# A change to a kernel

A Trainium2 kernel in raw Bass. Each change is traced through the code before it is run; then its result is given, and at the end why.

## The kernel

This version passes the check below. Parts that the changes do not touch are left out, as marked.

~~~python
import concourse.bass as bass
from concourse import mybir
from contextlib import ExitStack, contextmanager
import numpy as np
P=128
F32=mybir.dt.float32; F16=mybir.dt.float16; BF16=mybir.dt.bfloat16; U32=mybir.dt.uint32
ALU = mybir.AluOpType
ACT = mybir.ActivationFunctionType
X_AX=mybir.AxisListType.X
NB,T,D,NH=8,512,256,256
C=16
I=128; NE=16; NX=NE+1
HEADS,DH,PM=16,64,4
# ... lines 14 to 17 left out
RANK=8
# ... lines 19 to 21 left out
CPG=EGRP*P
NGRP=EDGES//CPG
PRE=4
BPI_ATT=2
def loop(nc, eng, n):
    return nc.Fori(0,n,engines=bass.OrderedEngineSet([eng.engine]),hint_back_edge=True)
@contextmanager
def semaphores(nc, stage):
    taken=[]
    def take(name):
        taken.append(nc.alloc_semaphore(name=stage+name))
        return taken[-1]
    yield take
    nc.clear_and_free_semaphores(taken)
    nc.all_engine_barrier()
# ... lines 37 to 41 left out
            def _(pool):
                nc.gpsimd.memset(ident[:,:],0.0).then_inc(s,1)
                pool.wait_ge(s,1)
                nc.gpsimd.affine_select(out=ident[:,:],in_=ident[:,:],compare_op=ALU.not_equal,fill=1.0,base=0,pattern=[[-1,P]],channel_multiplier=1).then_inc(s,1)
                pool.wait_ge(s,2)
def dense_stage(nc, XT, HT, x, xT, condT, wT_in, h0T, loads):
    with ExitStack() as ctx:
        sb=lambda n,s,d=F32: ctx.enter_context(nc.sbuf_tensor("mod_"+n,s,d))
        sem=ctx.enter_context(semaphores(nc,"mod_"))
# ... lines 51 to 53 left out
        block=ctx.enter_context(nc.Block())
        @block.sync
        def _(sp):
            ctx.enter_context(nc.allow_non_contiguous_dma(reason="a few small vectors"))
            sp.dma_start(h0T[:,:,:],condT).then_inc(h_in,16)
            sp.dma_start(W[:,:,:],wT_in.rearrange("(k p) o -> p k o",p=P)).then_inc(w_in,16)
            for b in range(NB):
                if b>=2: sp.wait_ge(mixed,b-1)
                sp.dma_start(xn[:,b%2],x[b].rearrange("(k i h) f -> i k (h f)",k=2,h=2)).then_inc(x_in[b%2],16)
            sp.dma_start(XT[:,:,:,:],xT).then_inc(xt_in,16)
            for dst,src in loads: sp.dma_start(dst,src).then_inc(rest_in,16)
            sp.wait_ge(xt_in,16); sp.wait_ge(rest_in,16*len(loads))
        @block.gpsimd
        def _(pool):
            nc.gpsimd.memset(ones[:,:],1.0).then_inc(const,1)
            nc.gpsimd.memset(eps[:,:],1e-8).then_inc(const,1)
# ... lines 70 to 87 left out
        def _(act):
            act.wait_ge(const,2)
            for b in range(NB):
                act.wait_ge(summed,b+1)
                if b: act.wait_ge(inverted,b)
                nc.scalar.activation(rt[:,:],ps_n[:,0:D],ACT.Sqrt,bias=eps[:,0:1]).then_inc(rooted,1)
# ... lines 94 to 107 left out
def nystrom_stage(nc, HT, wqkv, out_w, out_b, conv, xg, ident, taps_dram):
    with ExitStack() as ctx:
        sb=lambda n,s,d=F32: ctx.enter_context(nc.sbuf_tensor("lm_"+n,s,d))
# ... lines 111 to 121 left out
            def _(pool):
                nc.gpsimd.memset(line[:,:],0.0).then_inc(zeroed,1)
                nc.gpsimd.memset(one[:,:],1.0).then_inc(const,1)
                nc.gpsimd.memset(qbd[:,:,:,:],0.0).then_inc(const,1)
                nc.gpsimd.memset(klbd[:,:,:],0.0).then_inc(const,1)
                nc.gpsimd.memset(bd[:,:],0.0).then_inc(const,1)
                nc.gpsimd.memset(A2b[:,:,:],0.0).then_inc(const,1)
                pool.wait_ge(const,5)
                for h in range(2): nc.gpsimd.memset(bd[h*DH:(h+1)*DH,h*DH:(h+1)*DH],1.0).then_inc(const,1)
            @block.sync
            def _(sp):
                sp.wait_ge(zeroed,1)
                sp.dma_start(line[:,P-1:P-1+TAPS],conv).then_inc(conv_in,16)
                sp.wait_ge(conv_in,16)
                sp.dma_start(taps_dram,line[:,:].rearrange("h (a l) -> h a l",a=1).broadcast_to([LH,P,P-1+WIN])).then_inc(line_out,16)
                sp.wait_ge(line_out,16)
                L=P-1+WIN
                sp.dma_start(taps[:,:,:],bass.AP(taps_dram.tensor,P-1,[[L-1,P],[P*L,LH],[1,WIN]])).then_inc(taps_in,16)
                sp.wait_ge(taps_in,16)
# ... lines 141 to 143 left out
                def step(i):
                    c_[0]+=1; i.then_inc(dv,1); dve.wait_ge(dv,c_[0])
# ... lines 146 to 256 left out
            dv,ac,st=[sem2(n) for n in ("dv","ac","st")]
# ... lines 258 to 298 left out
                def step(i):
                    c_[0]+=1; i.then_inc(dv,1); dve.wait_ge(dv,c_[0])
# ... lines 301 to 324 left out
            def _(act):
                for it in range(PINV):
                    act.wait_ge(st,2+5*it+5)
                    nc.scalar.activation(f(zt),ps[2][:,:],ACT.Copy,scale=0.25).then_inc(ac,1)
                act.wait_ge(st,2+5*PINV+2)
                nc.scalar.activation(o[:,:,:],po[:,:,:],ACT.Copy).then_inc(ac,1)
def adjacency_stage(nc, XT, HT, xg, rows_in, cols_in, vals_in, wq_w, wk_w, wv_w, wv_b, cols_dram):
    I32=mybir.dt.int32
    with ExitStack() as ctx:
        sb=lambda n,s,d=F32: ctx.enter_context(nc.sbuf_tensor("adj_"+n,s,d))
        sem=ctx.enter_context(semaphores(nc,"adj_"))
        ones=sb("ones",[P,P]); alpha=sb("alpha",[P,T]); wv=sb("wv",[P,2,D]); bv=sb("bv",[P,2])
# ... lines 337 to 385 left out
                def step(i):
                    c_[0]+=1; i.then_inc(dvp,1); dve.wait_ge(dvp,c_[0])
# ... lines 388 to 473 left out
        value,xled,sigd,squared,diffed,moved,mixed,doubled,enced=[sem(n) for n in "value,xled,sigd,squared,diffed,moved,mixed,doubled,enced".split(",")]
        xl=sb("xl",[P,2,2,T]); sg=sb("sg",[P,2,2,T]); en=sb("en",[P,2,2,T]); df=sb("df",[P,2,2,T])
        ps_v=ctx.enter_context(nc.psum_tensor("adj_v",[P,2,2,512],F32))
        block=ctx.enter_context(nc.Block())
        @block.tensor
        def _(pe):
            with pe.Fori(0,NB//2) as it:
                for s in range(2):
                    b=it*2+s
                    pe.wait_ge(xled,b-1) if s else pe.wait_ge(xled,it*2)
                    for o in range(2):
                        for k in range(2): i=nc.tensor.matmul(ps_v[:,s,o,:],wv[:,k,o*P:(o+1)*P],HT[:,k,bass.ds(b,1),:].rearrange("p a t -> p (a t)"),start=(k==0),stop=(k==1))
                    i.then_inc(value,1)
# ... lines 487 to 502 left out
        def _(act):
            with act.Fori(0,NB//2) as it:
                for s in range(2):
                    b=it*2+s
                    act.wait_ge(xled,b+1)
                    act.wait_ge(moved,b-1) if s else act.wait_ge(moved,it*2)
                    nc.scalar.activation(sg[:,s],xl[:,s],ACT.Sigmoid,scale=-1.0).then_inc(sigd,1)
                    act.wait_ge(sigd,b+1)
                    nc.scalar.activation(sg[:,s],sg[:,s],ACT.Square).then_inc(squared,1)
        @block.gpsimd
        def _(pool):
            with pool.Fori(0,NB//2) as it:
                for s in range(2):
                    b=it*2+s
                    pool.wait_ge(mixed,b-1) if s else pool.wait_ge(mixed,it*2)
                    pool.sem_inc(passed,1)
                    nc.gpsimd.tensor_tensor(en[:,s],HT[:,:,bass.ds(b,1),:].rearrange("p k a t -> p k (a t)"),xg[:,:,:],ALU.add).then_inc(enced,1)
                    pool.wait_ge(enced,b+1)
                    pool.wait_ge(xled,b+1)
                    pool.wait_ge(doubled,b-1) if s else pool.wait_ge(doubled,it*2)
                    pool.sem_inc(passed,1)
                    nc.gpsimd.tensor_tensor(df[:,s],xl[:,s],en[:,s],ALU.subtract).then_inc(diffed,1)
# ... lines 525 to 531 stand in the diff
        banks=ctx.enter_context(nc.psum_tensor("banks",[P,2,3,512],F32))
        xs=sb("xs",[P,2,2,2,C,NB],F16)
        wxp=sb("wxp",[P,2,2,1024],F16); whp=sb("whp",[P,2,2,1024],F16); bp=sb("bp",[P,1024],F16); bhi=sb("bhi",[1,1024],F16)
# ... lines 535 to 542 left out
        ones=sb("ones_rows",[P,C//2*NB],F16)
        x_staged=sem("x_staged"); x_hi=sem("x_hi"); cell_cleared=sem("cell_cleared"); zeroed=sem("zeroed"); zeros=sb("zeros",[P,C,NB]); x_fp32=sem("x_fp32"); xf=sb("xf",[P,2,C,NB]); split=sem("split"); hi_ready=sem("hi_ready"); wsplit=sem("wsplit"); h0split=sem("h0split"); x_projected=sem("x_projected")
        ig_ready=sem("ig_ready"); f_ready=sem("f_ready"); o_ready=sem("o_ready")
        ig_tanh=sem("ig_tanh"); f_sig=sem("f_sig")
        gain_ready=sem("gain_ready"); cell_ready=sem("cell_ready"); tanh_ready=sem("tanh_ready"); h_ready=sem("h_ready")
# ... lines 548 to 558 stand in the diff
            nc.gpsimd.memset(bp[:,:],0.0).then_inc(init,1)
            nc.gpsimd.memset(zeros[:,:,:],0.0).then_inc(zeroed,1)
            pool.wait_ge(zeroed,1)
            pool.sem_inc(hist_saved,4)
            def stage(buf,first,before):
                for k in range(2):
                    nc.gpsimd.tensor_copy(xf[:,k], XT[:,k,:,bass.ds(first,C)].rearrange("p b s -> p s b")).then_inc(x_fp32,1)
# ... lines 566 to 568 left out
                    nc.gpsimd.tensor_tensor(xs[:,buf,1,k], xf[:,k], xs[:,buf,0,k], ALU.subtract).then_inc(x_staged,1)
            stage(0,0,0)
            stage(1,C,2)
            with loop(nc,pool,NIT) as it:
                for st in range(2):
# ... lines 574 to 576 left out
                    for u in range(2):
                        nc.gpsimd.tensor_copy(HT[:,u,:,bass.ds(it*2*C+st*C,C)].rearrange("p b t -> p t b"), hist[:,u,st*C:(st+1)*C,:]).then_inc(hist_saved,1)
        @block.tensor
        def _(pe):
            def project(st,half,bank,n):
                col=column(bank,n); steps=slice(half*HALF,(half+1)*HALF); out=gate_bank(st,bank)[:,n,steps]
                nc.tensor.matmul(out, bp[:,col:col+128], ones[:,:], start=(half==0 and n==0),stop=False,skip_group_check=True)
                for k in range(2):
                    for wpart,xpart in ((0,0),(1,0),(0,1)):
# ... lines 586 to 597 stand in the diff
                        col=column(bank,n); out=gate_bank(st,bank)[:,n,cs]
                        for wpart,hpart in (((0,0),(1,0)) if hi else ((0,1),)):
                            last=nc.tensor.matmul(out, whp[:,wpart,k,col:col+128], hp[:,k,hpart], start=False,stop=True,skip_group_check=True)
                return last
# ... lines 602 to 607 stand in the diff
                    recur(st,cs,IG,False).then_inc(ig_ready,1)
                    recur(st,cs,F,True)
                    recur(st,cs,F,False).then_inc(f_ready,1)
                    recur(st,cs,O,True)
                    recur(st,cs,O,False).then_inc(o_ready,1)
# ... lines 613 to 620 stand in the diff
                    st,cs=divmod(s,C)
                    act.wait_ge(ig_ready, it*2*C+s+1)
                    nc.scalar.activation(ig[:,:,:].rearrange("p g (u b) -> p (g u) b",u=2), gate_bank(st,0)[:,:,cs], ACT.Tanh, scale=0.5).then_inc(ig_tanh,1)
# ... lines 624 to 626 left out
                    nc.scalar.activation(og[:,:,:], gate_bank(st,2)[:,:,cs], ACT.Sigmoid)
                    act.wait_ge(cell_ready, it*2*C+s+1)
# ... lines 629 to 643 stand in the diff
                nc.vector.tensor_tensor(hp[:,k,1],h0T[:,k],hp[:,k,0],ALU.subtract).then_inc(h0split,1)
            nc.vector.memset(carry[:,:],0.0).then_inc(cell_cleared,1)
            nc.vector.memset(keep[:,:,:],0.0).then_inc(cell_cleared,1)
            dve.wait_ge(cell_cleared,2)
            with loop(nc,dve,NIT) as it:
                for s in range(2*C):
# ... lines 650 to 656 left out
                    if s%C==0:
                        dve.wait_ge(hist_saved, it*4+2*(s//C)+2)
# ... lines 659 to 664 stand in the diff
    W_=NP_*P
    S=NP_*BPI
    QT=T//P
# ... lines 668 to 685 left out
    with ExitStack() as ctx:
        sb=lambda n,s,d=F32: ctx.enter_context(nc.sbuf_tensor(c_.name+"_"+n,s,d))
        sem=ctx.enter_context(semaphores(nc,c_.name+"_"))
        HB=c_.h_buffers
        hT=sb("hT",[P,HB,2,2,PM+T],F16)
        V=sb("V",[P,4,ROWS,2,2,DH+2],F16)
        QK=sb("QK",[P,4,2,2,PM+T],F16)
# ... lines 693 to 702 left out
        h_hi,h_ready,cleared,proj,evac,turned,summed,hi,lo,pm_kept=[sem(n) for n in "h_hi,h_ready,cleared,proj,evac,turned,summed,hi,lo,pm_kept".split(",")]
# ... lines 704 to 709 left out
        block=ctx.enter_context(nc.Block())
# ... lines 711 to 716 left out
        def _(pe):
# ... lines 718 to 788 left out
            def values(it,n,t):
# ... lines 790 to 794 left out
                for tt in ([t,QT] if rope and t==QT-1 else [t]):
                    for h in range(2):
                        for a in query_tiles(tt):
                            at=weights_at(tt,a); out=acc[:,h,a*(DH+1):(a+1)*(DH+1)]
# ... lines 799 to 1021 left out
        def _(pool):
# ... lines 1023 to 1029 left out
            def low(it,j):
                n,what=divmod(j,2)
                pool.wait_ge(hi,it*2*S+j+1)
                dst=QK[:,n%4,what,:,PM:PM+T] if what else QK[:,n%4,0,:,0:T]
# ... lines 1034 to 1059 left out
def attention_stage(nc, XT, HT, w_qkvT, w_outT, pmT, pmV, rope, ident):
    with ExitStack() as ctx:
        sb=lambda n,s,d=F32: ctx.enter_context(nc.sbuf_tensor("att_"+n,s,d))
        sem=ctx.enter_context(semaphores(nc,"att_"))
        w=sb("w",[P,2,2,3*INNER_],F16)
        wo=sb("wo",[P,PAIRS,D]); tab=sb("rope",[P,2,T]); pmk=sb("pmk",[P,PAIRS,2,PM],F16); pmv=sb("pmv",[PM,PAIRS,2,P],F16)
        after=sb("after",[P,P],BF16); ones=sb("ones",[P,P],BF16); identb=sb("identb",[P,P],BF16); identh=sb("identh",[PM,P],F16)
        with ExitStack() as c1:
            st=c1.enter_context(nc.sbuf_tensor("attw_st",[P,2,2,512],F32)); pk32=c1.enter_context(nc.sbuf_tensor("attw_pk",[P,PAIRS,PM],F32)); pv32=c1.enter_context(nc.sbuf_tensor("attw_pv",[PM,PAIRS,P],F32))
            sem1=c1.enter_context(semaphores(nc,"attw_"))
# ... lines 1070 to 1084 left out
            def _(act):
                for c in range(NCH):
                    act.wait_ge(ld[c%2],16*(c//2+1))
                    nc.scalar.activation(w[:,0,:,c*512:(c+1)*512],st[:,c%2],ACT.Copy).then_inc(hi,1)
# ... lines 1089 to 1102 left out
            def _(pool):
                n=[0]
                def step(i):
                    n[0]+=1; i.then_inc(g,1); pool.wait_ge(g,n[0])
                step(nc.gpsimd.memset(after[:,:],0.0))
                step(nc.gpsimd.affine_select(out=after[:,:],in_=after[:,:],compare_op=ALU.is_ge,fill=MASKED,base=0,pattern=[[-1,P]],channel_multiplier=1))
                step(nc.gpsimd.memset(ones[:,:],1.0))
        c=Core(); c.pairs=PAIRS; c.rope=True; c.pm=PM; c.w=w; c.wo=wo; c.tab=tab; c.pmk=pmk; c.pmv=pmv; c.after=after; c.ones=ones; c.identb=identb; c.identh=identh; c.ident=ident; c.name='att'
        c.batch_per_turn=BPI_ATT; c.h_buffers=BPI_ATT; c.w_of=lambda n: w
        attention_core(nc,XT,HT,c)
def rope_table():
    inv=np.float32(1.0)/np.power(np.float32(10000.0),np.arange(0,DH,2,dtype=np.float32)/np.float32(DH)).astype(np.float32)
    f=(np.arange(T,dtype=np.float32)[:,None]*inv[None,:]).astype(np.float32)
    f=np.repeat(f,2,axis=-1).T
# ... lines 1117 to 1123 stand in the diff
        NP0=K0//2
        gate=sb("gate",[P,NB,NP0]); idx=sb("idx",[1,NB*K0],I32); bias=sb("bias",[P,NB,3,NP0]); wo=sb("wo",[P,NP0,D]); bo_s=sb("bo",[P,2])
        identb=sb("identb",[P,P],BF16); ones=sb("ones",[P,P],BF16); gated_bias=sb("gated_bias",[P,NB,NP0])
        with ExitStack() as c1:
            sb1=lambda n,s,d=F32: c1.enter_context(nc.sbuf_tensor("pick_"+n,s,d))
            sem=c1.enter_context(semaphores(nc,"pick_"))
            wr=sb1("wr",[P,2,H0]); brs=sb1("br",[1,H0]); one=sb1("one",[1,NB]); hm=sb1("hm",[P,2,NB]); lg=sb1("lg",[NB,H0]); heads_i=sb1("heads_i",[P,NB*K0,H0],I32); heads=sb1("heads",[P,NB*K0,H0]); idb=sb1("idb",[P,NB*K0],I32); idf=sb1("idf",[P,NB*K0]); is_head=sb1("is_head",[P,NB*K0,H0]); term=sb1("term",[P,3,NB*K0,H0]); bt=sb1("bt",[P,3,H0]); sc=sb1("sc",[NB,8]); dist=sb1("dist",[NB,H0]); top=sb1("top",[NB,8]); ti=sb1("ti",[NB,8],U32); e4=sb1("e4",[NB,K0]); g=sb1("g",[NB,K0])
            pl=c1.enter_context(nc.psum_tensor("pick_l",[P,512],F32))
            ld,ldb,ids,mean,lgd,dv,ex,den,wr_out,picked,bl,e0s,all_biases,spread=[sem(n) for n in "ld,ldb,ids,mean,lgd,dv,ex,den,wr_out,picked,bl,e0s,all_biases,spread".split(",")]
            block=c1.enter_context(nc.Block())
            @block.sync
            def _(sp):
# ... lines 1136 to 1139 left out
                sp.dma_start(bo_s[:,:],bo.rearrange("(k p) -> p k",p=P)).then_inc(ldb,16)
                for q,src in enumerate((bq,bk,bv)):
                    for h in range(2): sp.dma_start(bt[h*DH:(h+1)*DH,q],src.rearrange("(n d) -> d n",d=DH)).then_inc(all_biases,16)
                sp.wait_ge(dv,8)
                sp.dma_start(i_dram,ti[:,0:K0].bitcast(I32)).then_inc(wr_out,16)
                sp.wait_ge(dv,12)
                sp.dma_start(g_dram,g[:,:]).then_inc(wr_out,16)
                sp.wait_ge(wr_out,32)
                sp.dma_start(idx[:,:],i_dram.rearrange("(a b) k -> a (b k)",a=1)).then_inc(picked,16)
                for h in range(2):
                    sp.dma_start(gate[h*DH:(h+1)*DH,:,:],g_dram.rearrange("b (n h) -> h b n",h=2)[h:h+1].broadcast_to([DH,NB,NP0])).then_inc(bl,16)
# ... lines 1151 to 1157 stand in the diff
                nc.gpsimd.memset(ones[:,:],1.0).then_inc(ids,1)
                nc.gpsimd.iota(heads_i[:,:,:],pattern=[[0,NB*K0],[1,H0]],base=0,channel_multiplier=0).then_inc(ids,1)
            @block.tensor
            def _(pe):
                pe.wait_ge(ld,32); pe.wait_ge(ids,1); pe.wait_ge(mean,2)
                for k in range(2): nc.tensor.matmul(pl[0:NB,0:H0],hm[:,k,:],wr[:,k,:],start=(k==0),stop=False)
                nc.tensor.matmul(pl[0:NB,0:H0],one[:,:],brs[:,:],start=False,stop=True).then_inc(lgd,1)
            @block.scalar
            def _(act):
                act.wait_ge(dv,4)
                nc.scalar.activation(dist[:,:],lg[:,:],ACT.Exp,bias=sc[:,0:1],accum_out=sc[:,1:2]).then_inc(ex,1)
                act.wait_ge(dv,9)
                nc.scalar.activation(e4[:,:],top[:,0:K0],ACT.Exp,bias=sc[:,2:3],accum_out=sc[:,3:4]).then_inc(ex,1)
                nc.scalar.activation(sc[:,4:5],sc[:,2:3],ACT.Exp).then_inc(ex,1)
# ... lines 1172 to 1174 left out
                def step(i):
                    n[0]+=1; i.then_inc(dv,1); dve.wait_ge(dv,n[0])
# ... lines 1177 to 1209 left out
        c.bo=bo_s
        c.batch_per_turn=2; c.h_buffers=2; c.w_of=lambda n: w[:,(n//NP0)%2]
        c.bias=lambda b,what,n: bias[:,bass.ds(b,1),what,n]
# ... lines 1213 to 1215 left out
        def select(nc,block,ctx_,hi):
            @block.sync
            def _(sp):
                with sp.Fori(0,NB+2) as it:
                    sp.wait_ge(c.w_ready,it)
                    for kk in range(K0):
                        r=sp.value_load(idx[0:1,bass.ds((it%NB)*K0+kk,1)],min_val=0,max_val=H0-1)
                        for q,src in enumerate((Wq,Wk,Wv)):
                            at=q*K0*DH+kk*DH
                            sp.dma_start(wst[:,:,at:at+DH],src[:,bass.ds(r*DH,DH)].rearrange("(k p) n -> p k n",p=P)).then_inc(w_loaded,16)
        c.select=select
        def high_weights(act,b,n):
            act.wait_ge(w_loaded,(b+1)*16*3*K0)
            nc.scalar.activation(c.w_of(n)[:,0],wst[:,:,:],ACT.Copy).then_inc(w_hi,1)
        def low_weights(pool,b,n):
            pool.wait_ge(w_hi,b+1)
# ... lines 1232 to 1326 stand in the diff
        block=ctx.enter_context(nc.Block())
        def at_b(X,k,it): return X[:,k,bass.ds(it,1),:].rearrange("p a t -> p (a t)")
# ... lines 1329 to 1390 left out
def expert_weights(wall,part,x,w,k):
    at={"gate":0,"up":2*I,"down":4*I}[w]+k*I
    n=D if w=="down" else I
    return wall[:,part,x,at:at+n] if isinstance(x,int) else wall[:,part,bass.ds(x,1),at:at+n].rearrange("p a n -> p (a n)")
def rnn_dispatch_stage(nc, XT, HT, Wx, Wh, bias, h0T, gate_w, gate_b, swg, swu, swd, ewg, ewu, ewd, ident, wall, tile_row, last_row, group_experts, pad, pad_row, rows_dram):
    with ExitStack() as ctx:
        sb=lambda n,s,d=F32: ctx.enter_context(nc.sbuf_tensor("rnn_"+n,s,d))
        sem=ctx.enter_context(semaphores(nc,"rnn_"))
# ... lines 1399 to 1404 left out
        wx=sb("wx",[P,2,D]); wh=sb("wh",[P,2,D]); b=sb("b",[1,D])
        xs=sb("xs",[P,2,2,2,2,C//2,NB],F16)
        xf=sb("xf",[P,2,2,C//2,NB]); zeros=sb("zeros",[P,C//2,NB])
        wxp=sb("wxp",[P,2,2,D],F16); whp=sb("whp",[P,2,2,D],F16); bp=sb("bp",[P,D],F16); bhi=sb("bhi",[1,D],F16)
# ... lines 1409 to 1416 left out
        loaded=sem("loaded"); init=sem("init"); zeroed=sem("zeroed"); wsplit=sem("wsplit"); h0split=sem("h0split")
# ... lines 1418 to 1422 left out
        tagged=[sem(f"tagged{c}") for c in range(2)]; sent=[sem(f"sent{c}") for c in range(2)]; dv=sem("dv"); first_rows=sem("first_rows"); dve_passed=sem("dve_passed"); pool_passed=sem("pool_passed")
        def pre(st,par): return banks[:,st,par,0:2*W].rearrange("p (u s b) -> p u s b",u=2,b=NB)
        def h_tile(k,sp): return hist[:,k,sp].rearrange("p b s -> p (b s)")
        base=HT[:,:,:,:].rearrange("p k b t -> p (k b t)").rearrange("p (j d) -> p j d",d=D)
        block=ctx.enter_context(nc.Block())
# ... lines 1428 to 1447 left out
        def _(pool):
# ... lines 1449 to 1455 left out
            def stage(st,half,done):
                n=0
                for par in range(2):
                    for k in range(2):
                        src=XT[:,k,:,:].rearrange("p b (s q) -> p q s b",q=2)[:,par]
# ... lines 1461 to 1534 left out
                return nc.tensor.matmul(pa,hid[:,xpart],expert_weights(wall,wpart,NE,"down",0),start=False,stop=(n==2),skip_group_check=True)
# ... lines 1536 to 1562 left out
            def step(half,cs,st,first=False):
                par=cs%2; j=cs//2
                for hpart,ready,wparts in ((0,hi_ready,(0,1)),(1,h_ready,(0,))):
                    if not (first and cs==0): pe.wait_ge(ready, half*C+cs)
                    for k in range(2):
                        for u in range(2):
                            for wpart in wparts:
                                last=nc.tensor.matmul(pre(st,par)[:,u,j], whp[:,wpart,k,u*P:u*P+P], hp[:,k,hpart], start=False,stop=True,skip_group_check=True)
                last.then_inc(pre_ready,1)
# ... lines 1572 to 1624 left out
            def step(half,cs,st):
                par=cs%2; j=cs//2
                act.wait_ge(pre_ready, half*C+cs+1)
                nc.scalar.activation(hp[:,:,0], pre(st,par)[:,:,j], ACT.Tanh).then_inc(hi_ready,1)
                nc.scalar.activation(hist[:,:,st,:,cs], pre(st,par)[:,:,j], ACT.Tanh).then_inc(h_fp32,1)
# ... lines 1630 to 1719 left out
            def step(half,cs,st):
                dve.wait_ge(h_fp32, half*C+cs+1)
                nc.vector.tensor_tensor(hp[:,:,1], hist[:,:,st,:,cs], hp[:,:,0], ALU.subtract).then_inc(h_ready,1)
# ... lines 1723 to 1793 left out
def expert_stage(nc, XT, HT, ident, wall, tile_row, last_row, group_experts, pad, pad_row, rows_dram, found_dram, out):
    NT=NB*T//P; REGION=NB*T+P; FULL=2*NT; MAXT=FULL+NE; ROW=D+2; I32=mybir.dt.int32
    base=HT[:,:,:,:].rearrange("p k b t -> p (k b t)").rearrange("p (j d) -> p j d",d=D)
    room=XT[:,:,:,:].rearrange("p k b t -> p (k b t)")
    with ExitStack() as c2:
        sb2=lambda n,s,d=F32: c2.enter_context(nc.sbuf_tensor("exp_"+n,s,d))
        sem2=c2.enter_context(semaphores(nc,"exp_"))
        G=4; NG=MAXT//G; NF=FULL//G; NC=NT//G; XB=6; YB=4
# ... lines 1802 to 1809 left out
        block=c2.enter_context(nc.Block())
        def words(g,d): return xt[:,g%XB].bitcast(d)
        @block.sync
        def _(sp):
# ... lines 1814 to 1824 left out
            for m in range(NC):
                if m>=2: sp.wait_ge(paired,m-1)
                for c in range(2):
                    at=c*NB*T+m*G*P
# ... lines 1829 to 1833 left out
        def _(pool):
            for e in range(NE):
                nc.gpsimd.indirect_dma_start(rows_dram[:,:],bass.IndirectOffsetOnAxis(pad_row[:,e:e+1],0),pad[:,e,:],None).then_inc(pads_sent,16)
            for g in range(NG):
                for i in range(G):
                    if i%2==0: pool.wait_ge(y_kept[i//2],g+1)
                    nc.gpsimd.indirect_dma_start(found_dram[:,:],bass.IndirectOffsetOnAxis(words(g,U32)[:,i,D:D+1],0),yt[:,g%YB,i],None).then_inc(scattered[g%YB],16)
# ... lines 1841 to 1873 left out
                        last=nc.tensor.matmul(pd[i//2][:,i%2],hid[:,g%2,xpart,i*P:(i+1)*P],expert_weights(wall,wpart,e,"down",0),start=(n==0 and i%2==0),stop=(n==2),skip_group_check=True)
# ... lines 1875 to 1905 left out
        def _(dve):
# ... lines 1907 to 1917 left out
            for g in range(NG):
# ... lines 1919 to 1923 left out
                nc.vector.tensor_tensor(hid[:,g%2,1],tg[:,g%2],hid[:,g%2,0],ALU.subtract).then_inc(lo,1)
                if g: keep_out(g-1)
            keep_out(NG-1)
            for m in range(NC):
                dve.wait_ge(back[m%2],32*(m//2+1))
                if m>=2: dve.wait_ge(stored[m%2],16*NB*(m//2))
# ... lines 1930 to 1949 stand in the diff
        XT=sb("XT",[P,2,NB,T]); HT=sb("HT",[P,2,NB,T]); ident=sb("ident",[P,P]); h0T=sb("h0T",[P,2,NB])
        taps_dram=nc.dram_tensor("taps_scratch",[LH,P,P-1+WIN],F32).ap(); cols_dram=nc.dram_tensor("cols_scratch",[EDGES],F16).ap()
        g_dram=nc.dram_tensor("gates_scratch",[NB,K0],F32).ap(); i_dram=nc.dram_tensor("picked_scratch",[NB,K0],mybir.dt.int32).ap()
        rows_dram=nc.dram_tensor("expert_rows_scratch",[NE*(NB*T+2*P)+2*P,D+2],mybir.dt.int32).ap(); found_dram=nc.dram_tensor("expert_found_scratch",[2*NB*T+2*NE*P,D],F32).ap()
        make_ident(nc,ident)
        with ExitStack() as c:
            sb0=lambda n,s: c.enter_context(nc.sbuf_tensor(n,s,F32))
            wqkv=sb0("lm_wqkv",[P,2,3*LI]); out_w=sb0("lm_out_w",[P,LP,D]); out_b=sb0("lm_out_b",[P,2]); xg=sb0("xg",[P,2,T])
            dense_stage(nc,XT,HT,a["x"],a["xT"],a["condT"],a["L0_cond_weightT"],h0T,[
                (wqkv[:,:,:],a["L0_attn_qkv_w"].rearrange("(k p) n -> p k n",p=P)),
                (out_w[:,:,:],a["L0_attn_out_w"].rearrange("(k p) n -> p k n",p=P)),
# ... lines 1961 to 1975 stand in the diff
        pad=sb("pad_rows",[P,NE,D+2],mybir.dt.int32); pad_row=sb("pad_row",[P,NE],U32)
        rnn_dispatch_stage(nc,XT,HT,a["L1_cond2_Wx"],a["L1_cond2_Wh"],a["L1_cond2_b"],h0T,*[a["L1_ffn_"+n] for n in ("gate_w","gate_b","shared_wg","shared_wu","shared_wd","experts_wg","experts_wu","experts_wd")],ident,wall,tile_row,last_row,group_experts,pad,pad_row,rows_dram)
        expert_stage(nc,XT,HT,ident,wall,tile_row,last_row,group_experts,pad,pad_row,rows_dram,found_dram,out)
_AS_THEY_ARE=["x","cond_1024","L0_attn_adj_cols","L0_attn_wq","L0_attn_wk","L0_attn_wv_w","L0_attn_wv_b","L0_attn_qkv_w","L0_attn_out_w","L0_attn_out_b",
    "L0_cond2_Wx","L0_cond2_Wh","L0_cond2_b","L0_ffn_Wq","L0_ffn_bq","L0_ffn_Wk","L0_ffn_bk","L0_ffn_Wv","L0_ffn_bv","L0_ffn_Wr","L0_ffn_br","L0_ffn_Wo","L0_ffn_bo",
    "L1_cond_base_down","L1_cond_ln_gamma","L1_cond_ln_beta","L1_cond_W1","L1_cond_bias1","L1_cond_W2","L1_cond_bias2","L1_attn_norm_weight",
    "L1_cond2_Wx","L1_cond2_Wh","L1_cond2_b","L1_ffn_gate_w","L1_ffn_gate_b","L1_ffn_shared_wg","L1_ffn_shared_wu","L1_ffn_shared_wd","L1_ffn_experts_wg","L1_ffn_experts_wu","L1_ffn_experts_wd"]
def kernel(**inputs):
# ... lines 1984 to 1987 left out
    given={n: _np.asarray(v) for n,v in inputs.items()}
# ... lines 1989 to 2012 left out
~~~

## The check

Each version is built for the chip and then run in the instruction-level simulator with its race detector on. The run must end, and the outputs must be finite and agree with the reference within bounds. A version can fail by a data race, a semaphore race, a deadlock, NaN or inf, wrong values, a read of memory that it has not written, or a refusal by the build. The simulator fills memory that was never written with NaN and refuses most reads of bytes that still belong to an earlier tile. The race detector takes semaphore waits and drains, with what follows from them, as order. Queue order serves between TensorE's matmuls and transposes, except in the row-tile case below; on another engine it does not order a compute instruction's write after an earlier compute instruction's read, whatever the distance. It also counts as data races, when nothing orders them, two engines on one PSUM bank and 32-partition quadrant, reads included; two matmuls from different row tiles of one tiling mode into one bank and quadrant; and two Pool instructions in which different Q7 cores both read or both write the same 16 partitions, the cores being counted from each operand's start partition. A wait on an engine's compute instruction covers its earlier compute instructions. Most reads of SBUF or PSUM bytes last written under another tensor's name are refused, padding included.

## Change 1, to the kernel above

~~~diff
--- before.py
+++ after.py
@@ -525,7 +525,7 @@
                     pool.wait_ge(moved,b+1)
                     pool.sem_inc(passed,1)
                     nc.gpsimd.tensor_tensor(df[:,s],df[:,s],en[:,s],ALU.add).then_inc(mixed,1)
-def lstm_stage(nc, XT, HT, wx, wh, bias, h0T, T=T):
+def lstm_stage(nc, XT, HT, wx, wh, bias, h0T, g, W2, ident, T=T):
     with ExitStack() as ctx:
         sb=lambda n,s,d=F32: ctx.enter_context(nc.sbuf_tensor(n,s,d))
         sem=ctx.enter_context(semaphores(nc,"lstm_"))
@@ -548,11 +548,23 @@
         hist_saved=sem("hist_saved")
         init=sem("init")
         NIT=T//(2*C); HALF=C//2
+        PIECE=P*RANK; w2=sb("gen_w2",[P,2,PIECE+RANK]); BR=NB*RANK
+        ps_w=ctx.enter_context(nc.psum_tensor("gen_ps_w",[P,512],F32)); ps_r=ctx.enter_context(nc.psum_tensor("gen_ps_r",[P,512],F32))
+        hT,b2,wT,wR=[g[n] for n in ("hT","b2","wT","wR")]
+        w2_in=sem("w2_in"); generated=sem("generated"); sp_passed=sem("sp_passed"); biased=sem("biased"); rows=sem("rows"); w_hi=sem("w_hi")
         block=ctx.enter_context(nc.Block())
         IG,F,O=[(0,n) for n in range(4)],[(1,n) for n in range(2)],[(2,n) for n in range(2)]
         TILES=IG+F+O
         def gate_bank(st,bank): return banks[:,st,bank,0:(4 if bank==0 else 2)*C*NB].rearrange("p (n s b) -> p n s b",s=C,b=NB)
         def column(bank,n): return ((0,128,768,896),(256,384),(512,640))[bank][n]
+        @block.sync
+        def _(sp):
+            with loop(nc,sp,NIT) as it:
+                sp.wait_ge(generated,it+1)
+                sp.sem_inc(sp_passed,1)
+                for k in range(2):
+                    piece=W2[k*P:(k+1)*P,:].rearrange("p (a n) -> p a n",n=PIECE)[:,bass.ds((it>>1).with_bounds(min_val=0,max_val=7),1),:].rearrange("p a n -> p (a n)")
+                    sp.dma_start(w2[:,k,bass.ds(RANK//2-(it&1)*(RANK//2),PIECE)],piece).then_inc(w2_in,16)
         @block.gpsimd
         def _(pool):
             nc.gpsimd.memset(ones[:,:],1.0).then_inc(init,1)
@@ -586,12 +598,20 @@
                         last=nc.tensor.matmul(out, wxp[:,wpart,k,col:col+128], xs[:,st,xpart,k,steps], start=False,stop=False,skip_group_check=True)
                 return last
             pe.wait_ge(init,2)
-            pe.wait_ge(wsplit,7)
-            pe.wait_ge(h0split,4)
+            pe.wait_ge(w_hi,1)
+            pe.wait_ge(wsplit,4)
             pe.wait_ge(x_staged,2)
+            pe.sem_inc(generated,1)
+            def generate(it,m):
+                r_,k=divmod(m,2)
+                w=w2[:,k,RANK//2:RANK//2+PIECE].rearrange("p (d r) -> p r d",r=RANK)[:,r_]
+                return nc.tensor.matmul(ps_w[:,bass.ds((it*(RANK//2)+r_)*NB,NB)],w,hT[:,k],start=(k==0),stop=(k==1),skip_group_check=True)
             for half in range(2):
                 for tile in TILES: last=project(0,half,*tile)
             last.then_inc(x_projected,1)
+            pe.wait_ge(w_hi,2)
+            pe.wait_ge(wsplit,5)
+            pe.wait_ge(h0split,4)
             def recur(st,cs,tiles,hi):
                 for k in range(2):
                     for bank,n in tiles:
@@ -602,6 +622,7 @@
             with loop(nc,pe,NIT) as it:
                 for s in range(2*C):
                     st,cs=divmod(s,C)
+                    if s==C: pe.wait_ge(w2_in,it*32+32)
                     pe.wait_ge(hi_ready, it*2*C+s)
                     recur(st,cs,IG,True)
                     pe.wait_ge(h_ready, it*2*C+s)
@@ -613,8 +634,16 @@
                     if cs==0: pe.wait_ge(x_staged, it*4+4+2*st)
                     last=project(1-st,cs//HALF,*TILES[cs%HALF])
                     if cs==C-1: last.then_inc(x_projected,1)
+                    if st==1 and cs%2==1: last=generate(it,cs//2)
+                    if s==2*C-1: last.then_inc(generated,1)
+            pe.wait_ge(biased,8)
+            for j,q in enumerate((0,3)):
+                for o in range(2): i=nc.tensor.transpose(ps_r[0:BR,j*D+o*P:j*D+(o+1)*P],wT[:,q,o,:],ident[:,:])
+            i.then_inc(rows,1)
         @block.scalar
         def _(act):
+            nc.scalar.activation(wxp[:,0],wx[:,:,:],ACT.Copy).then_inc(w_hi,1)
+            nc.scalar.activation(whp[:,0],wh[:,:,:],ACT.Copy).then_inc(w_hi,1)
             act.wait_ge(cell_cleared,2)
             with loop(nc,act,NIT) as it:
                 for s in range(2*C):
@@ -629,15 +658,15 @@
                     nc.scalar.activation(tc[:,:,:].rearrange("p u b -> p (u b)"), cell, ACT.Tanh, scale=0.5).then_inc(tanh_ready,1)
         @block.vector
         def _(dve):
-            for n,(src,dst) in enumerate(((wx,wxp),(wh,whp))):
-                nc.vector.tensor_copy(dst[:,0],src[:,:,:]).then_inc(wsplit,1)
-                dve.wait_ge(wsplit,2*n+1)
-                nc.vector.tensor_tensor(dst[:,1],src[:,:,:],dst[:,0],ALU.subtract).then_inc(wsplit,1)
+            dve.wait_ge(w_hi,1)
+            nc.vector.tensor_tensor(wxp[:,1],wx[:,:,:],wxp[:,0],ALU.subtract).then_inc(wsplit,1)
             dve.wait_ge(init,2)
             nc.vector.tensor_copy(bhi[0:1,:],bias[0:1,:]).then_inc(wsplit,1)
-            dve.wait_ge(wsplit,5)
+            dve.wait_ge(wsplit,2)
             nc.vector.tensor_copy(bp[0:1,:],bhi[0:1,:]).then_inc(wsplit,1)
             nc.vector.tensor_tensor(bp[32:33,:],bias[0:1,:],bhi[0:1,:],ALU.subtract).then_inc(wsplit,1)
+            dve.wait_ge(w_hi,2)
+            nc.vector.tensor_tensor(whp[:,1],wh[:,:,:],whp[:,0],ALU.subtract).then_inc(wsplit,1)
             for k in range(2):
                 nc.vector.tensor_copy(hp[:,k,0],h0T[:,k]).then_inc(h0split,1)
                 dve.wait_ge(h0split,2*k+1)
@@ -659,6 +688,13 @@
                     nc.vector.tensor_tensor(hist[:,:,s],og[:,:,:],tc[:,:,:],ALU.mult).then_inc(split,1)
                     dve.wait_ge(split,it*2*C+s+1)
                     nc.vector.tensor_tensor(hp[:,:,1],hist[:,:,s],hp[:,:,0],ALU.subtract).then_inc(h_ready,1)
+            dve.wait_ge(generated,NIT+1)
+            for q in range(4):
+                for k in range(2):
+                    at=(q*2+k)*BR
+                    nc.vector.tensor_tensor(wT[:,q,k,:].rearrange("p (b r) -> p b r",r=RANK),ps_w[:,at:at+BR].rearrange("p (r b) -> p b r",b=NB),b2[:,q,k:k+1,:].broadcast_to([P,NB,RANK]),ALU.add).then_inc(biased,1)
+            dve.wait_ge(rows,1)
+            nc.vector.tensor_copy(wR[:,:,:],ps_r[0:BR,:].rearrange("p (q d) -> p q d",q=2))
 class Core: pass
 def attention_core(nc, XT, HT, c_):
     NP_,BPI,PM,rope=c_.pairs,c_.batch_per_turn,c_.pm,c_.rope
@@ -1117,7 +1153,7 @@
     sign=np.where(np.arange(DH)%2==0,-1,1).astype(np.float32)[:,None]
     one=np.stack([np.cos(f),np.sin(f)*sign],1).astype(np.float32)
     return np.ascontiguousarray(np.concatenate([one,one],0))
-def ffn0_stage(nc, XT, HT, Wq,bq,Wk,bk,Wv,bv,Wr,br,Wo,bo, ident, g_dram, i_dram, prefetch, prefetched):
+def ffn0_stage(nc, XT, HT, Wq,bq,Wk,bk,Wv,bv,Wr,br,Wo,bo, ident, g_dram, i_dram):
     with ExitStack() as ctx:
         sb=lambda n,s,d=F32: ctx.enter_context(nc.sbuf_tensor("sel_"+n,s,d))
         I32=mybir.dt.int32
@@ -1151,7 +1187,6 @@
                 sp.dma_start(idb[:,:],i_dram.rearrange("(a b) k -> a (b k)",a=1).broadcast_to([P,NB*K0])).then_inc(spread,16)
                 sp.wait_ge(picked,16); sp.wait_ge(bl,32)
                 sp.wait_ge(ldb,32)
-                for dst,src in prefetch: sp.dma_start(dst,src).then_inc(prefetched,16)
             @block.gpsimd
             def _(pool):
                 nc.gpsimd.memset(one[:,:],1.0).then_inc(ids,1)
@@ -1232,95 +1267,12 @@
             nc.gpsimd.tensor_tensor(c.w_of(n)[:,1],wst[:,:,:],c.w_of(n)[:,0],ALU.subtract).then_inc(c.w_ready,1)
         c.high_weights=high_weights; c.low_weights=low_weights
         attention_core(nc,XT,HT,c)
-def cond1_stage(nc, XT, HT, cond, base_up_T, base_down, ln_gamma, ln_beta, W1, bias1, w2, w2_in, W2, bias2, norm_weight, ident):
+def cond1_stage(nc, XT, HT, g):
     BR=NB*RANK
     with ExitStack() as ctx:
         sb=lambda n,s,d=F32: ctx.enter_context(nc.sbuf_tensor("adapt_"+n,s,d))
         sem=ctx.enter_context(semaphores(nc,"adapt_"))
-        up=sb("up",[P,2,D]); down=sb("down",[P,2,D]); mask=sb("mask",[BR,NB]); wT=sb("wT",[P,4,2,BR]); wR=sb("wR",[BR,2,D]); nw=sb("nw",[P,2]); eps=sb("eps",[P,1]); ones=sb("ones",[P,P])
-        with ExitStack() as c1:
-            sb1=lambda n,s,d=F32: c1.enter_context(nc.sbuf_tensor("gen_"+n,s,d))
-            sem1=c1.enter_context(semaphores(nc,"gen_"))
-            w2_last=sb1("w2_last",[P,2,D*RANK]); w1=sb1("w1",[P,2,D]); b1=sb1("b1",[P,2]); b2=sb1("b2",[P,4,2,RANK]); ga=sb1("gamma",[P,2]); be=sb1("beta",[P,2])
-            c=sb1("c",[NB,D]); sq=sb1("sq",[NB,D]); st=sb1("stats",[NB,5]); cT=sb1("cT",[P,2,NB]); hT=sb1("hT",[P,2,NB])
-            ps_c=c1.enter_context(nc.psum_tensor("gen_ps_c",[P,512],F32)); ps_h=c1.enter_context(nc.psum_tensor("gen_ps_h",[P,512],F32)); ps_w=c1.enter_context(nc.psum_tensor("gen_ps_w",[P,512],F32)); ps_r=c1.enter_context(nc.psum_tensor("gen_ps_r",[P,512],F32))
-            cond_in=sem1("cond_in"); small_in=sem1("small_in"); last_in=sem1("last_in"); const=sem1("const"); dv=sem1("dv"); root=sem1("root"); turned=sem1("turned"); hid=sem1("hid"); gel=sem1("gel"); made=sem1("made"); rows=sem1("rows")
-            block=c1.enter_context(nc.Block())
-            @block.sync
-            def _(sp):
-                c1.enter_context(nc.allow_non_contiguous_dma(reason="a few small vectors"))
-                sp.dma_start(c[:,:],cond).then_inc(cond_in,16)
-                sp.dma_start(w1[:,:,:],W1.rearrange("(k p) n -> p k n",p=P)).then_inc(small_in,16)
-                sp.dma_start(w2_last[:,:,:],W2[:,3*D*RANK:].rearrange("(k p) n -> p k n",p=P)).then_inc(last_in,16)
-                for dst,src in ((b1,bias1),(ga,ln_gamma),(be,ln_beta),(nw,norm_weight)):
-                    sp.dma_start(dst[:,:],src.rearrange("(k p) -> p k",p=P)).then_inc(small_in,16)
-                for q in range(4): sp.dma_start(b2[:,q],bias2.rearrange("(q k p r) -> q p k r",q=4,k=2,r=RANK)[q]).then_inc(small_in,16)
-                sp.dma_start(up[:,:,:],base_up_T.rearrange("(k p) n -> p k n",p=P)).then_inc(small_in,16)
-                sp.dma_start(down[:,:,:],base_down.rearrange("(k p) n -> p k n",p=P)).then_inc(small_in,16)
-            @block.gpsimd
-            def _(pool):
-                nc.gpsimd.memset(ones[:,:],1.0).then_inc(const,1)
-                nc.gpsimd.memset(eps[:,:],float(np.finfo(np.float32).eps)).then_inc(const,1)
-                nc.gpsimd.memset(st[:,4:5],1e-5).then_inc(const,1)
-                nc.gpsimd.memset(mask[:,:],1.0).then_inc(const,1)
-                pool.wait_ge(const,4)
-                nc.gpsimd.affine_select(out=mask[:,:],in_=mask[:,:],compare_op=ALU.is_ge,fill=0.0,base=0,pattern=[[-RANK,NB]],channel_multiplier=1).then_inc(const,1)
-                pool.wait_ge(const,5)
-                nc.gpsimd.affine_select(out=mask[:,:],in_=mask[:,:],compare_op=ALU.is_ge,fill=0.0,base=RANK-1,pattern=[[RANK,NB]],channel_multiplier=-1).then_inc(const,1)
-            @block.vector
-            def _(dve):
-                n=[0]
-                def step(i):
-                    n[0]+=1; i.then_inc(dv,1); dve.wait_ge(dv,n[0])
-                dve.wait_ge(cond_in,16)
-                X_=mybir.AxisListType.X
-                step(nc.vector.tensor_reduce(out=st[:,0:1],in_=c[:,:],axis=X_,op=ALU.add))
-                step(nc.vector.tensor_scalar(st[:,0:1],st[:,0:1],1.0/D,None,ALU.mult))
-                step(nc.vector.tensor_scalar(c[:,:],c[:,:],st[:,0:1],None,ALU.subtract))
-                step(nc.vector.tensor_tensor(sq[:,:],c[:,:],c[:,:],ALU.mult))
-                step(nc.vector.tensor_reduce(out=st[:,1:2],in_=sq[:,:],axis=X_,op=ALU.add))
-                dve.wait_ge(root,1)
-                step(nc.vector.reciprocal(st[:,3:4],st[:,2:3]))
-                step(nc.vector.tensor_scalar(c[:,:],c[:,:],st[:,3:4],None,ALU.mult))
-                dve.wait_ge(turned,1); dve.wait_ge(small_in,16*11)
-                for k in range(2): step(nc.vector.tensor_scalar(cT[:,k],ps_c[:,k*NB:(k+1)*NB],ga[:,k:k+1],be[:,k:k+1],ALU.mult,ALU.add))
-                dve.wait_ge(made,1)
-                for q in range(4):
-                    for k in range(2):
-                        at=(q*2+k)*BR
-                        i=nc.vector.tensor_tensor(wT[:,q,k,:].rearrange("p (b r) -> p b r",r=RANK),ps_w[:,at:at+BR].rearrange("p (r b) -> p b r",b=NB),b2[:,q,k:k+1,:].broadcast_to([P,NB,RANK]),ALU.add)
-                step(i)
-                dve.wait_ge(rows,1)
-                step(nc.vector.tensor_copy(wR[:,:,:],ps_r[0:BR,:].rearrange("p (q d) -> p q d",q=2)))
-            @block.scalar
-            def _(act):
-                act.wait_ge(dv,5); act.wait_ge(const,3)
-                nc.scalar.activation(st[:,2:3],st[:,1:2],ACT.Sqrt,scale=1.0/D,bias=st[:,4:5]).then_inc(root,1)
-                act.wait_ge(hid,1)
-                for k in range(2): i=nc.scalar.activation(hT[:,k],ps_h[:,k*NB:(k+1)*NB],ACT.Gelu,bias=b1[:,k:k+1])
-                i.then_inc(gel,1)
-            @block.tensor
-            def _(pe):
-                pe.wait_ge(dv,7)
-                for k in range(2): i=nc.tensor.transpose(ps_c[:,k*NB:(k+1)*NB],c[:,k*P:(k+1)*P],ident[0:NB,0:NB])
-                i.then_inc(turned,1)
-                pe.wait_ge(dv,9)
-                for o in range(2):
-                    for k in range(2): i=nc.tensor.matmul(ps_h[:,o*NB:(o+1)*NB],w1[:,k,o*P:(o+1)*P],cT[:,k],start=(k==0),stop=(k==1))
-                i.then_inc(hid,1)
-                pe.wait_ge(gel,1)
-                pe.wait_ge(w2_in,32); pe.wait_ge(last_in,16)
-                for q in range(4):
-                    for o in range(2):
-                        for r in range(RANK):
-                            for k in range(2):
-                                at=((q*2+o)*RANK+r)*NB
-                                i=nc.tensor.matmul(ps_w[:,at:at+NB],(w2[:,k,q*D*RANK:(q+1)*D*RANK] if q<3 else w2_last[:,k]).rearrange("p (d r) -> p d r",r=RANK)[:,o*P:(o+1)*P,r],hT[:,k],start=(k==0),stop=(k==1))
-                i.then_inc(made,1)
-                pe.wait_ge(dv,10)
-                for j,q in enumerate((0,3)):
-                    for o in range(2): i=nc.tensor.transpose(ps_r[0:BR,j*D+o*P:j*D+(o+1)*P],wT[:,q,o,:],ident[:,:])
-                i.then_inc(rows,1)
+        up,down,mask,wT,wR,nw,eps,ones=[g[n] for n in "up,down,mask,wT,wR,nw,eps,ones".split(",")]
         u=sb("u",[BR,T]); v=sb("v",[BR,T]); mid=sb("mid",[P,2,T]); sq=sb("sq",[P,2,2,T]); rs=sb("rs",[P,2,T]); rr=sb("rr",[P,2,T])
         ps_u=ctx.enter_context(nc.psum_tensor("adapt_ps_u",[P,512],F32)); ps_v=ctx.enter_context(nc.psum_tensor("adapt_ps_v",[P,512],F32)); ps_m=ctx.enter_context(nc.psum_tensor("adapt_ps_m",[P,2,512],F32)); ps_o=ctx.enter_context(nc.psum_tensor("adapt_ps_o",[P,2,512],F32)); ps_n=ctx.enter_context(nc.psum_tensor("adapt_ps_n",[P,2,512],F32))
         u_done,u_kept,mid_done,gelled,v_done,v_kept,o_done,added,squared,summed,rooted,inverted,scaled=[sem(n) for n in "u_done,u_kept,mid_done,gelled,v_done,v_kept,o_done,added,squared,summed,rooted,inverted,scaled".split(",")]
@@ -1930,20 +1882,66 @@
                 nc.vector.tensor_tensor(ob[:,m%2],found[:,m%2,0],found[:,m%2,1],ALU.add).then_inc(paired,1)
                 dve.wait_ge(paired,m+1)
                 nc.vector.tensor_tensor(ob[:,m%2],ob[:,m%2],base[:,m*G:(m+1)*G],ALU.add).then_inc(summed,1)
-def load_lstm_weights(nc, wx, wh, bias, Wx, Wh, b):
+def prepare_stage(nc, wx, wh, bias, g, early, ident):
     with ExitStack() as ctx:
-        sem=ctx.enter_context(semaphores(nc,"lstm_")); loaded=sem("loaded"); doubled=sem("doubled")
+        sem1=ctx.enter_context(semaphores(nc,"gen_"))
+        sq=ctx.enter_context(nc.sbuf_tensor("gen_sq",[NB,D],F32)); st=ctx.enter_context(nc.sbuf_tensor("gen_stats",[NB,5],F32)); cT=ctx.enter_context(nc.sbuf_tensor("gen_cT",[P,2,NB],F32))
+        ps_c=ctx.enter_context(nc.psum_tensor("gen_ps_c",[P,512],F32)); ps_h=ctx.enter_context(nc.psum_tensor("gen_ps_h",[P,512],F32))
+        const=sem1("const"); dv=sem1("dv"); root=sem1("root"); turned=sem1("turned"); hid=sem1("hid"); gel=sem1("gel"); doubled=sem1("doubled"); early_in=sem1("early_in"); weights_in=sem1("weights_in")
+        c,w1,b1,ga,be,hT,ones,eps,mask=[g[n] for n in "c,w1,b1,gamma,beta,hT,ones,eps,mask".split(",")]
         block=ctx.enter_context(nc.Block())
         @block.sync
         def _(sp):
-            sp.dma_start(wx[:,:,:],Wx.rearrange("(k p) n -> p k n",p=P)).then_inc(loaded,16)
-            sp.dma_start(wh[:,:,:],Wh.rearrange("(k p) n -> p k n",p=P)).then_inc(loaded,16)
-            sp.dma_start(bias[:,:],b.rearrange("(a n) -> a n",a=1)).then_inc(loaded,16)
+            ctx.enter_context(nc.allow_non_contiguous_dma(reason="a few small vectors"))
+            for n,(to,given) in enumerate(early): sp.dma_start(to,given).then_inc(early_in if n<5 else weights_in,16)
+        @block.gpsimd
+        def _(pool):
+            nc.gpsimd.memset(ones[:,:],1.0).then_inc(const,1)
+            nc.gpsimd.memset(eps[:,:],float(np.finfo(np.float32).eps)).then_inc(const,1)
+            nc.gpsimd.memset(st[:,4:5],1e-5).then_inc(const,1)
+            nc.gpsimd.memset(mask[:,:],1.0).then_inc(const,1)
+            pool.wait_ge(const,4)
+            nc.gpsimd.affine_select(out=mask[:,:],in_=mask[:,:],compare_op=ALU.is_ge,fill=0.0,base=0,pattern=[[-RANK,NB]],channel_multiplier=1).then_inc(const,1)
+            pool.wait_ge(const,5)
+            nc.gpsimd.affine_select(out=mask[:,:],in_=mask[:,:],compare_op=ALU.is_ge,fill=0.0,base=RANK-1,pattern=[[RANK,NB]],channel_multiplier=-1).then_inc(const,1)
+            pool.wait_ge(const,6)
         @block.vector
         def _(dve):
-            dve.wait_ge(loaded,48)
+            n=[0]
+            def step(i):
+                n[0]+=1; i.then_inc(dv,1); dve.wait_ge(dv,n[0])
+            dve.wait_ge(early_in,80)
+            X_=mybir.AxisListType.X
+            step(nc.vector.tensor_reduce(out=st[:,0:1],in_=c[:,:],axis=X_,op=ALU.add))
+            step(nc.vector.tensor_scalar(st[:,0:1],st[:,0:1],1.0/D,None,ALU.mult))
+            step(nc.vector.tensor_scalar(c[:,:],c[:,:],st[:,0:1],None,ALU.subtract))
+            step(nc.vector.tensor_tensor(sq[:,:],c[:,:],c[:,:],ALU.mult))
+            step(nc.vector.tensor_reduce(out=st[:,1:2],in_=sq[:,:],axis=X_,op=ALU.add))
+            dve.wait_ge(root,1)
+            step(nc.vector.reciprocal(st[:,3:4],st[:,2:3]))
+            step(nc.vector.tensor_scalar(c[:,:],c[:,:],st[:,3:4],None,ALU.mult))
+            dve.wait_ge(turned,1)
+            for k in range(2): step(nc.vector.tensor_scalar(cT[:,k],ps_c[:,k*NB:(k+1)*NB],ga[:,k:k+1],be[:,k:k+1],ALU.mult,ALU.add))
+            dve.wait_ge(weights_in,160)
             for w in (wx[:,:,3*NH:4*NH],wh[:,:,3*NH:4*NH],bias[:,3*NH:4*NH]): nc.vector.tensor_scalar(w,w,2.0,None,ALU.mult).then_inc(doubled,1)
             dve.wait_ge(doubled,3)
+        @block.scalar
+        def _(act):
+            act.wait_ge(dv,5); act.wait_ge(const,3)
+            nc.scalar.activation(st[:,2:3],st[:,1:2],ACT.Sqrt,scale=1.0/D,bias=st[:,4:5]).then_inc(root,1)
+            act.wait_ge(hid,1)
+            for k in range(2): i=nc.scalar.activation(hT[:,k],ps_h[:,k*NB:(k+1)*NB],ACT.Gelu,bias=b1[:,k:k+1])
+            i.then_inc(gel,1)
+            act.wait_ge(gel,1)
+        @block.tensor
+        def _(pe):
+            pe.wait_ge(dv,7)
+            for k in range(2): i=nc.tensor.transpose(ps_c[:,k*NB:(k+1)*NB],c[:,k*P:(k+1)*P],ident[0:NB,0:NB])
+            i.then_inc(turned,1)
+            pe.wait_ge(dv,9)
+            for o in range(2):
+                for k in range(2): i=nc.tensor.matmul(ps_h[:,o*NB:(o+1)*NB],w1[:,k,o*P:(o+1)*P],cT[:,k],start=(k==0),stop=(k==1))
+            i.then_inc(hid,1)
 def build(nc, a, out):
     with ExitStack() as ctx:
         sb=lambda n,s,d=F32: ctx.enter_context(nc.sbuf_tensor(n,s,d))
@@ -1961,15 +1959,21 @@
                 (out_b[:,:],a["L0_attn_out_b"].rearrange("(k p) -> p k",p=P))])
             nystrom_stage(nc,HT,wqkv,out_w,out_b,a["L0_attn_taps"],xg,ident,taps_dram)
             adjacency_stage(nc,XT,HT,xg,a["adj_rowsT"],a["L0_attn_adj_cols"],a["adj_valsT"],a["L0_attn_wq"],a["L0_attn_wk"],a["L0_attn_wv_w"],a["L0_attn_wv_b"],cols_dram)
-        with ExitStack() as c:
-            sb0=lambda n,s: c.enter_context(nc.sbuf_tensor(n,s,F32))
-            wx=sb0("lstm_wx",[P,2,4*NH]); wh=sb0("lstm_wh",[P,2,4*NH]); bias=sb0("lstm_bias",[1,4*NH])
-            load_lstm_weights(nc,wx,wh,bias,a["L0_cond2_Wx"],a["L0_cond2_Wh"],a["L0_cond2_b"])
-            lstm_stage(nc,XT,HT,wx,wh,bias,h0T)
-        late=ctx.enter_context(ExitStack())
-        w2=late.enter_context(nc.sbuf_tensor("gen_w2",[P,2,3*D*RANK],F32)); w2_in=late.enter_context(semaphores(nc,"prefetch_"))("w2_in")
-        ffn0_stage(nc,XT,HT,*[a["L0_ffn_"+n] for n in ("Wq","bq","Wk","bk","Wv","bv","Wr","br","Wo","bo")],ident,g_dram,i_dram,[(w2[:,k],a["L1_cond_W2"][k*P:(k+1)*P,0:3*D*RANK]) for k in range(2)],w2_in)
-        cond1_stage(nc,XT,HT,a["cond_1024"],a["L1_cond_base_upT"],*[a["L1_cond_"+n] for n in ("base_down","ln_gamma","ln_beta","W1","bias1")],w2,w2_in,a["L1_cond_W2"],a["L1_cond_bias2"],a["L1_attn_norm_weight"],ident)
+        late=ctx.enter_context(ExitStack()); g={}
+        for n,shape in (("up",[P,2,D]),("down",[P,2,D]),("mask",[NB*RANK,NB]),("wT",[P,4,2,NB*RANK]),("wR",[NB*RANK,2,D]),("nw",[P,2]),("eps",[P,1]),("ones",[P,P])): g[n]=late.enter_context(nc.sbuf_tensor("adapt_"+n,shape,F32))
+        soon=late.enter_context(ExitStack())
+        for n,shape in (("c",[NB,D]),("w1",[P,2,D]),("b1",[P,2]),("b2",[P,4,2,RANK]),("gamma",[P,2]),("beta",[P,2]),("hT",[P,2,NB])): g[n]=soon.enter_context(nc.sbuf_tensor("gen_"+n,shape,F32))
+        wx,wh,bias=[soon.enter_context(nc.sbuf_tensor("lstm_"+n,shape,F32)) for n,shape in (("wx",[P,2,4*NH]),("wh",[P,2,4*NH]),("bias",[1,4*NH]))]
+        by_p=lambda x: a[x].rearrange("(k p) n -> p k n",p=P)
+        vector=lambda x: a[x].rearrange("(k p) -> p k",p=P)
+        early=[
+            (g["c"][:,:],a["cond_1024"]),(g["w1"][:,:,:],by_p("L1_cond_W1")),(g["b1"][:,:],vector("L1_cond_bias1")),(g["gamma"][:,:],vector("L1_cond_ln_gamma")),(g["beta"][:,:],vector("L1_cond_ln_beta")),(wx[:,:,:],by_p("L0_cond2_Wx")),(wh[:,:,:],by_p("L0_cond2_Wh")),(bias[:,:],a["L0_cond2_b"].rearrange("(a n) -> a n",a=1)),(g["nw"][:,:],vector("L1_attn_norm_weight")),
+            (g["up"][:,:,:],by_p("L1_cond_base_upT")),(g["down"][:,:,:],by_p("L1_cond_base_down"))]+[(g["b2"][:,q],a["L1_cond_bias2"].rearrange("(q k p r) -> q p k r",q=4,k=2,r=RANK)[q]) for q in range(4)]
+        prepare_stage(nc,wx,wh,bias,g,early,ident)
+        lstm_stage(nc,XT,HT,wx,wh,bias,h0T,g,a["L1_cond_W2"],ident)
+        soon.close()
+        ffn0_stage(nc,XT,HT,*[a["L0_ffn_"+n] for n in ("Wq","bq","Wk","bk","Wv","bv","Wr","br","Wo","bo")],ident,g_dram,i_dram)
+        cond1_stage(nc,XT,HT,g)
         late.close()
         attention_stage(nc,XT,HT,a["L1_attn_w_qkvT"],a["L1_attn_w_outT"],a["L1_attn_memory_keys"],a["L1_attn_memory_values"],a["rope"],ident)
         wall=sb("expert_weights",[P,2,NX,3*D],F16); tile_row=sb("tile_row",[P,1],mybir.dt.int32); last_row=sb("last_row",[P,NE],mybir.dt.int32); group_experts=sb("group_experts",[1,2*NB*T//P//4],mybir.dt.int32)
~~~

### Trace

1. Hunks in order.
   - `lstm_stage` gains `g, W2, ident`. It adds `w2` `[P,2,1032]` F32, one-bank PSUM tensors `ps_w` and `ps_r`, and semaphores `w2_in, generated, sp_passed, biased, rows, w_hi`.
   - A new SP loop loads W2 pieces.
   - PE: the initial waits are split, and `generate`, a `w2_in` wait, `generated` increments and final transposes are added.
   - ACT now makes `wxp[:,0]` and `whp[:,0]`. DVE's split is reordered, so `wsplit` totals 5 instead of 7.
   - DVE's tail forms `wT` and `wR`.
   - `ffn0_stage` loses the prefetch, and `cond1_stage` loses its inner block.
   - `prepare_stage` replaces `load_lstm_weights`.
   - `build` opens `late` earlier, with other contents, and adds the lifetime `soon`.

2. W2 indexing. PIECE=1024 and W2 has 4·256·8=8192 columns, so there are 8 pieces; NIT=512/32=16 gives `it>>1` in 0..7. Piece q·2+o holds 128 d by 8 r.
   - Even `it` stores at column 4, so columns 4..1027 are written. `generate` reads 4+8d+r_ with r_ in 0..3, which is piece element 8d+r_, so r=r_.
   - Odd `it` stores at column 0, so 4+8d+r_ is piece element 8d+(r_+4). The largest column read is 4+1016+3=1023, inside the written 0..1023.
   - All eight r are covered over two trips, and columns 1024..1031 are never read on odd trips. The indexing is right.

3. `ps_w` columns. The output starts at `(it*4+r_)*NB`. With it=2·piece+odd this is (piece·8+r)·8, the removed code's `((q*2+o)*RANK+r)*NB`. The last is (60+3)·8=504, ending at 512, exactly one bank.
   - Could the `start` clear harm a partial sum? m=2r_ has `start=True` and m=2r_+1 adds to the same columns. Between them PE writes only `banks`, another tensor. Later starts clear bits and leave finished data, because the Trainium skill's PSUM page says `first_mm` clears bits and not data.

4. SP/PE handshake.
   - Before the loop `pe.sem_inc(generated,1)` gives 1. SP trip 0 waits for 1 and issues two DMAs, so `w2_in` reaches 32.
   - PE at s=16 waits for 32, and at s=17,19,..,31 runs m=0..7. At s=31 `last` is first the projection, which takes `x_projected`, then `generate(it,7)`, which takes `generated`, giving 2.
   - Trip 7: SP waits for 8, PE waits for 256, and the value becomes 9. Trip 15: SP waits for 16, PE waits for 512, and the value becomes 17=NIT+1, which DVE awaits.
   - Could two DMAs on one semaphore fool the wait? Only that trip's two are in flight, because the next pair needs `generated`, and PE waits for the full 32.
   - Overwriting `w2` follows the last matmul's completion, and MATMULs complete in order. `sp_passed` has no waiter and cannot block.

5. Weight split.
   - ACT writes `wxp[:,0]` (`w_hi` 1) and `whp[:,0]` (2). DVE waits for 1 before reading `wxp[:,0]`, and gets `wsplit` 1. `bhi` gives 2, and `dve.wait_ge(wsplit,2)` stands before both readers of `bhi`. The two `bp` rows give 3 and 4.
   - DVE waits for `w_hi` 2 before `whp[:,1]`, which gives 5.
   - PE projects after `w_hi` 1, `wsplit` 4, `x_staged` 2 and `init` 2: `wxp` in both parts and `bp` are ready. Recurrence starts after `w_hi` 2, `wsplit` 5 and `h0split` 4, so `whp` and `hp` are ready.
   - `bp` is zeroed by Pool, and `dve.wait_ge(init,2)` still precedes the writes to it.
   - ACT then waits for `cell_cleared`, which DVE reaches without needing ACT's loop: no cycle.

6. DVE and PE tail. DVE waits for 17, then makes eight `tensor_tensor` adds with one PSUM input and one SBUF input each. The shapes are [P,8,8]: `(r b)` viewed as b r, and `b2` broadcast over b. `biased` reaches 8.
   - PE waits for 8, and transposes `wT[:,q,o,:]` ([128,64]) to `ps_r[0:64]` in four 128-column blocks, filling 512 columns. `rows` releases the copy to `wR` [64,2,256].
   - Does either engine meet the other in a bank? DVE reads `ps_w` after PE's last write there and `ps_r` after `rows`. PE writes `ps_r` only after all eight reads.

7. PSUM space. `banks` takes 6 banks, plus two makes 8, exactly full. Any further PSUM tensor would stand in lines 535-542, which are left out; the printed lines show none.

8. `prepare_stage`. `early` has 11+4=15 entries. n<5 gives c, w1, b1, gamma, beta: 80. The ten others are wx, wh, bias, nw, up, down and four b2: 160. DVE waits for both full counts.
   - `dv` runs 1..5, the root gives way to 6 and 7, then the transposes, then 8 and 9. PE waits for 7 and 9 match.
   - PE reads `w1` only after `dv` 9, itself after `early_in` 80. ACT's bias `b1` follows through `hid`.
   - ACT's eps column `st[:,4:5]` is covered by `const` 3. Both affine_selects are preceded by waits for 4 and 5.
   - `wx` doubling follows `weights_in` 160, and the next stage reads after `nc.all_engine_barrier()` in `semaphores`.

9. Removed waits in `cond1_stage`. `small_in` 16·11, `const`, `last_in` and `w2_in` guarded up, down, nw, mask, ones, eps and the generation. The first group is now finished in `prepare_stage`, and wT and wR by the end of `lstm_stage`. All are written under `adapt_` names in `late`, which outlives `cond1_stage`. `soon` closes after `hT`, `b2`, `wx` are last used. Whether lines 1329-1390 use a removed argument such as `ident` is not printed.

10. Lifetimes and space. `late` is near 9 KiB and `soon` near 24 KiB, beside XT and HT at 64 KiB; `w2` adds 8.1 KiB, and the old 48 KiB prefetch is gone during `ffn0_stage`. No name is repeated among the live ones printed.

11. New dynamic operands. SP's W2 slice carries explicit bounds 0..7. Its destination offset is 4 or 0, with 1028 ≤ 1032. The matmul output offset stays within 512. Whether the builder derives bounds for `it&1` cannot be seen here; the values themselves are legal.

12. Weighing. No ordering fault, missing write or index error is found. The riskiest new access is the DMA rewriting `w2` at a shifted offset while PE consumes it; `sp.wait_ge(generated,it+1)` and `pe.wait_ge(w2_in,it*32+32)` close it. What remains open is unseen: a hidden PSUM tensor, a removed argument still used in `cond1_stage`, or a builder refusal of a dynamic offset. The forecast is a pass.

Verdict before the run: it passes the check (chance of passing: 80 in 100).

### Result

The version passed the check. It also gave the right result on a Trainium2 chip.

## Why change 1 passed

A near version failed with a data race:

~~~text
PsumBankConflict: PSUM bank conflict (core 0): DVE READ(gen_ps_w) and the earlier PE WRITE(gen_ps_w) both use PSUM bank 6, partitions 0-31, and nothing orders them: the earlier instruction is PE instruction #30130 and engine DVE is only synchronized with PE instructions through #30122.
Prior Instruction I-4392 :  PE Matmult out=[dt.float32@gen_ps_w_set:R[PE_tmp_4271][[512, 128], [1, 8]]] in=[dt.float32@gen_hT_set+8:[[16, 128], [1, 8]], dt.float32@gen_w2_set+1039:[[2064, 128], [8, 128]]] start_tensor_calc=False stop_tensor_calc=True tile_size=(128, 128) tile_position=(0, 0)  update:S[lstm_generated]++1
[cut]
~~~

From that version to this one (the hunks that bear on the fault; one other is left out):

~~~diff
--- before.py
+++ after.py
@@ -637,5 +637,4 @@
                     if st==1 and cs%2==1: last=generate(it,cs//2)
                     if s==2*C-1: last.then_inc(generated,1)
-            pe.sem_inc(made,1)
             pe.wait_ge(biased,8)
             for j,q in enumerate((0,3)):
@@ -690,5 +689,5 @@
                     dve.wait_ge(split,it*2*C+s+1)
                     nc.vector.tensor_tensor(hp[:,:,1],hist[:,:,s],hp[:,:,0],ALU.subtract).then_inc(h_ready,1)
-            dve.wait_ge(made,1)
+            dve.wait_ge(generated,NIT+1)
             for q in range(4):
                 for k in range(2):
~~~

The place most easily broken is DVE's first read of `ps_w` after the loop. Nothing in DVE's own recurrence follows the last `generate(it,7)`. The line that keeps it right is `dve.wait_ge(generated,NIT+1)`. The value 17 is one bare `pe.sem_inc(generated,1)` before the loop plus 16 increments by `last.then_inc(generated,1)`, so it needs the completion of trip 15's matmul.

The near version waited on `made`, raised by a bare `pe.sem_inc(made,1)` after the loop. The message names the pair: DVE's read of `gen_ps_w` and PE #30130, which carries `lstm_generated`, in bank 6, with DVE ordered only through #30122. The gap of eight fits the code: seven projection matmuls and one `generate` follow the matmul that raises `o_ready`, so #30122 is likely that one.

The deciding rule is in the Trainium skill's PSUM page and agrees with the message: a sequencer-only increment fires once earlier work is dispatched, not complete, so with no wait or drain before it the increment must sit on the producing matmul or a later one. The page's example uses a nop; that `sem_inc` behaves alike follows from the message.

The remaining bare `pe.sem_inc(generated,1)` is harmless: it only lets SP make its first load into `w2`, which PE has not yet read. By that page the near version could collide on a chip too; that was not run.

The trace in hindsight. The count in step 4 decided it: `generated` is taken by `generate(it,7)` and reaches 17=NIT+1, "which DVE awaits"; step 6 uses it for `ps_w`. The trace did not set a matmul's own increment against a bare `pe.sem_inc`, the difference the near run turns on, and step 12 ranked the `w2` rewrite as riskiest instead.

Steps 7, 9 and 11 left doubts on unprinted lines or the builder: a further PSUM tensor in the left-out lines, a removed argument used later in `cond1_stage`, and bounds for `it&1`. The pass settles that none stops the build or the run. The message's bank 6 for `gen_ps_w` fits `banks` filling the first six.

To carry over. When a hand-off from PE to another engine guards a PSUM read, check that the awaited increment is attached to the last matmul that writes the bank or to a later one, or comes behind a PE wait on such a matmul or a drain, and is not on a bare `sem_inc` with neither before it, and count that the awaited value needs that matmul.
